# A change to a kernel

A Trainium2 kernel in Tile for eight cores. Each change is traced through the code before it is run; then its result is given, and at the end why.

## The inputs

From the reference program:

~~~python
kernel_name = 'mk_recurrent_d1_jaxref_r8_4fe92c'
~~~

The reference program's inputs, by name, type and shape, before any split over the cores:

~~~text
L0_attn_x: bfloat16 [8, 512, 128]
L0_attn_uv_w: bfloat16 [128, 256]
L0_attn_o_w: bfloat16 [128, 128]
L0_attn_rpe_pos_w: bfloat16 [1, 32]
L0_attn_rpe_ln_w: bfloat16 [3, 32]
L0_attn_rpe_ln_b: bfloat16 [3, 32]
L0_attn_rpe_fc_w: bfloat16 [3, 32, 32]
L0_attn_rpe_out_ln_w: bfloat16 [32]
L0_attn_rpe_out_ln_b: bfloat16 [32]
L0_attn_rpe_out_w: bfloat16 [32, 128]
L0_ffn_W1: bfloat16 [8, 128, 512]
L0_ffn_b1: bfloat16 [8, 512]
L0_ffn_W2: bfloat16 [8, 512, 128]
L0_ffn_b2: bfloat16 [8, 128]
L0_ffn_Wr: bfloat16 [128, 8]
L0_ffn_br: bfloat16 [8]
L0_ffn_gamma: bfloat16 [128]
L0_ffn_beta: bfloat16 [128]
~~~

## The kernel

This version passes the check below.

~~~python
import ml_dtypes
import numpy as np
import concourse.bass as bass
from concourse import mybir
from concourse.libnrt import PhysicalAddress
from concourse.replica_groups import get_dma_mask_from_physical, logical_to_physical_core_id
F32 = mybir.dt.float32
BF = mybir.dt.bfloat16
U32 = mybir.dt.uint32
AF = mybir.ActivationFunctionType
ALU = mybir.AluOpType
AX = mybir.AxisListType
ET = mybir.EngineType
EPS = 1e-5
def input_shard_spec():
    return {"L0_attn_x": (("core_a", "core_b", "hbm"), None, None)}
def _tables():
    idx = (4 * np.arange(128)[None, :] + np.arange(4)[:, None]).reshape(-1)
    k = idx.astype(np.float64) + 0.5
    def cs(rows):
        ang = 2 * np.pi * np.outer(rows, k) / 1024.0
        t = np.stack([np.cos(ang), np.sin(ang)], 1)
        t = t.reshape(4, 128, 2, 512).transpose(1, 0, 2, 3)
        return np.ascontiguousarray(t).astype(ml_dtypes.bfloat16)
    half = cs(idx + 0.5)
    whole = cs(idx.astype(np.float64))
    whole = np.ascontiguousarray(whole.reshape(128, 4, 2, 2, 256).transpose(3, 0, 1, 2, 4))
    q = np.arange(128)
    pack = np.zeros((128, 64 + 24 + 8), np.float32)
    pack[:, :64] = np.eye(128).astype(ml_dtypes.bfloat16).view(np.float32)
    for r in range(8):
        p = 4 * q + r // 2
        pos = p if r % 2 == 0 else -(p + 1)
        pack[:, 64 + 3 * r] = pos
        pack[:, 65 + 3 * r] = pos.astype(np.float64) ** 2
        pack[:, 66 + 3 * r] = np.where(np.abs(pos) < 512, 0.99 ** np.abs(pos) / 1024.0, 0.0)
    pack[:, 88:96] = np.arange(8)[None, :]
    return half, whole, pack
def kernel(tc, ins, outs):
    nc = tc.nc
    out = outs[0]
    half_np, whole_np, pack_np = _tables()
    half_d = nc.inline_tensor(half_np, name="dft_half")
    whole_d = nc.inline_tensor(whole_np, name="dft_whole")
    pack_d = nc.inline_tensor(pack_np, name="const_pack")
    x = ins["L0_attn_x"]
    V, A, G, T, S = nc.vector, nc.scalar, nc.gpsimd, nc.tensor, nc.sync
    with (
        tc.sbuf_pool(name="sb", bufs=1) as sb,
        tc.psum_pool(name="ps", bufs=1) as ps,
        tc.manual_schedule(engines={ET.PE, ET.Activation, ET.DVE, ET.Pool, ET.SP}),
    ):
        def st_(shape, dt, name):
            return sb.tile(shape, dt, name=name)
        def pt(shape, dt, name, tag):
            return ps.tile(shape, dt, name=name, tag=tag)
        xt = st_([128, 4, 128], BF, "xt")
        S.dma_start(out=xt[:], in_=x[0].rearrange("(p c) d -> p c d", p=128))
        pack = st_([128, 96], F32, "pack")
        S.dma_start(out=pack[:], in_=pack_d[:, :])
        wrow = st_([128, 32], BF, "wrow")
        S.dma_start(out=wrow[:], in_=ins["L0_attn_rpe_pos_w"][:, :].to_broadcast([128, 32]))
        wr = st_([128, 8], BF, "wr")
        S.dma_start(out=wr[:], in_=ins["L0_ffn_Wr"][:, :])
        uvw = st_([128, 256], BF, "uvw")
        S.dma_start(out=uvw[:], in_=ins["L0_attn_uv_w"][:, :])
        whole = [st_([128, 4, 2, 256], BF, f"whole{i}") for i in range(2)]
        half = st_([128, 4, 2, 512], BF, "half")
        b1all = st_([128, 8, 4], BF, "b1all")
        S.dma_start(out=b1all[:], in_=ins["L0_ffn_b1"][:, :].rearrange("e (p c) -> p e c", c=4))
        for i in range(2):
            S.dma_start(out=whole[i][:], in_=whole_d[i])
        fcw = st_([32, 3, 32], BF, "fcw")
        A.dma_start(out=fcw[:], in_=ins["L0_attn_rpe_fc_w"][:, :, :].rearrange("l f g -> f l g"))
        roww = st_([32, 128], BF, "roww")
        A.dma_start(out=roww[:], in_=ins["L0_attn_rpe_out_w"][:, :])
        A.preload_act_table(AF.Sqrt)
        zero_row = st_([128, 512], BF, "zero_row")
        V.memset(zero_row[:], 0.0)
        br = st_([1, 8], BF, "br")
        G.dma_start(out=br[:], in_=ins["L0_ffn_br"][:].rearrange("(o e) -> o e", o=1))
        lnp = st_([32, 8], BF, "lnp")
        with nc.allow_non_contiguous_dma(reason="small"):
            G.dma_start(out=lnp[:, 0:3], in_=ins["L0_attn_rpe_ln_w"][:, :].rearrange("l f -> f l"))
            G.dma_start(out=lnp[:, 4:7], in_=ins["L0_attn_rpe_ln_b"][:, :].rearrange("l f -> f l"))
            G.dma_start(out=lnp[:, 3:4], in_=ins["L0_attn_rpe_out_ln_w"][:].rearrange("(f o) -> f o", o=1))
            G.dma_start(out=lnp[:, 7:8], in_=ins["L0_attn_rpe_out_ln_b"][:].rearrange("(f o) -> f o", o=1))
        mhalf = st_([128, 4], F32, "mhalf")
        G.memset(mhalf[:], -0.5)
        eps = st_([128, 1], F32, "eps")
        V.memset(eps[:], EPS)
        ones_bf = st_([128, 128], BF, "ones_bf")
        V.memset(ones_bf[:], 1.0)
        pid = V.partition_id()
        ident = pack[:, 0:64].bitcast(BF)
        iota8 = pack[:, 88:96]
        wu = pt([128, 512], F32, "wu", "b5")
        def fill(n, w=512):
            for _ in range(n):
                T.matmul(wu[:, 0:w], lhsT=zero_row[:, 0:128], rhs=zero_row[:, 0:w], start=True, stop=True)
        fill(9)
        cs_ps = pt([128, 8], F32, "cs_ps", "b6")
        T.matmul(cs_ps[:], lhsT=ones_bf[:], rhs=wr[:], start=True, stop=True)
        st = st_([128, 4, 6], F32, "st")
        mv = st_([128, 4, 2], F32, "mv")
        for c in range(4):
            V.bn_stats(st[:, c], xt[:, c])
        for c in range(4):
            V.bn_aggr(mv[:, c], st[:, c])
        sd = st_([128, 4], F32, "sd")
        A.activation(sd[:], mv[:, :, 1], AF.Sqrt, bias=eps[:, 0:1])
        A.preload_act_table(AF.Silu)
        tab = st_([128, 3], F32, "tab")
        V.tensor_copy(tab[:], pack[:, bass.ds(pid * 3 + 64, 3)])
        wst = st_([128, 6], F32, "wst")
        wmv = st_([128, 2], F32, "wmv")
        V.bn_stats(wst[:], wrow[:])
        fs = st_([32, 3], F32, "fs")
        V.reduce_sum(fs[:], fcw[:], axis=AX.X)
        V.bn_aggr(wmv[:], wst[:])
        rr = [st_([128, 1], F32, f"rr{i}") for i in range(4)]
        ve = [st_([128, 1], F32, f"ve{i}") for i in range(4)]
        rn = st_([128, 2, 4], F32, "rn")
        hl = st_([128, 2, 4], BF, "hl")
        V.reciprocal(rn[:, 0], sd[:])
        with nc.allow_low_precision(reason="high part; the low part holds the rest"):
            V.reciprocal(hl[:, 0], sd[:])
        V.tensor_scalar(ve[0][:], tab[:, 1:2], wmv[:, 1:2], EPS, ALU.mult, ALU.add)
        G.tensor_tensor(rr[0][:], ve[0][:], mhalf[:, 0:1], ALU.pow)
        V.tensor_sub(hl[:, 1], rn[:, 0], hl[:, 0])
        V.scalar_tensor_tensor(rn[:, 1], mv[:, :, 0], -1.0, rn[:, 0], ALU.mult, ALU.mult)
        m_ps = pt([128, 1], F32, "m_ps", "b7")
        for z in range(2):
            for c in range(4):
                T.matmul(m_ps[:], lhsT=xt[:, c], rhs=hl[:, z, c : c + 1], start=(z + c == 0), stop=(z + c == 4))
        wrc = st_([128, 8], F32, "wrc")
        V.tensor_scalar(wrc[:], wr[:], 1.0 / 512.0, None, ALU.mult)
        fn = st_([32, 3], F32, "fn")
        V.tensor_scalar(fn[:], fs[:], -1.0 / 32.0, None, ALU.mult)
        wrf = st_([128, 8], F32, "wrf")
        V.scalar_tensor_tensor(wrf[:], cs_ps[:], -1.0 / 65536.0, wrc[:], ALU.mult, ALU.add)
        wc = st_([128, 32], F32, "wc")
        hn = [st_([128, 32], BF, f"hn{i}") for i in range(4)]
        V.tensor_scalar(wc[:], wrow[:], wmv[:, 0:1], tab[:, 0:1], ALU.subtract, ALU.mult)
        fcc = st_([32, 3, 32], BF, "fcc")
        V.tensor_scalar(fcc[:, 0], fcw[:, 0], fn[:, 0:1], None, ALU.add)
        xn = st_([128, 4, 128], BF, "xn")
        def norm_v(c):
            V.tensor_scalar(xn[:, c], xt[:, c], rn[:, 0, c : c + 1], rn[:, 1, c : c + 1], ALU.mult, ALU.add)
        def norm_a(c):
            A.activation(xn[:, c], xt[:, c], AF.Identity, scale=rn[:, 0, c : c + 1], bias=rn[:, 1, c : c + 1])
        mb = st_([128, 1], F32, "mb")
        V.tensor_copy(mb[:], m_ps[:])
        fill(1)
        lg_ps = pt([128, 8], F32, "lg_ps", "b7")
        T.matmul(lg_ps[:], lhsT=mb[:].to_broadcast([128, 128]), rhs=wrf[:], start=True, stop=False)
        T.matmul(lg_ps[:], lhsT=ones_bf[0:1, :], rhs=br[:], start=False, stop=True)
        norm_v(0)
        norm_a(2)
        norm_a(3)
        V.tensor_scalar(hn[0][:], wc[:], rr[0][:, 0:1], None, ALU.mult)
        xnT_ps = pt([128, 4, 128], BF, "xnT_ps", "b1")
        hT0 = pt([32, 128], BF, "hT0", "b0")
        T.transpose(xnT_ps[:, 0], xn[:, 0], ident)
        T.transpose(hT0[:], hn[0][:], ident)
        T.transpose(xnT_ps[:, 2], xn[:, 2], ident)
        norm_v(1)
        ls = st_([128, 8], F32, "ls")
        V.max(ls[:], lg_ps[:])
        T.transpose(xnT_ps[:, 1], xn[:, 1], ident)
        lnf = st_([32, 8], F32, "lnf")
        V.tensor_copy(lnf[:], lnp[:])
        ix = st_([128, 8], U32, "ix")
        V.max_index(ix[:], ls[:], lg_ps[:])
        T.transpose(xnT_ps[:, 3], xn[:, 3], ident)
        fill(2)
        a = [st_([32, 128], BF, f"a{i}") for i in range(4)]
        A.activation(a[0][:], hT0[:], AF.Silu, scale=lnf[:, 0:1], bias=lnf[:, 4:5])
        w1 = [st_([128, 512], BF, f"w1_{k}") for k in range(2)]
        w2 = [st_([128, 4, 128], BF, f"w2_{k}") for k in range(2)]
        b2 = [st_([1, 128], BF, f"b2_{k}") for k in range(2)]
        ev = []
        for k in range(2):
            e = S.value_load(ix[0:1, k : k + 1], min_val=0, max_val=7)
            ev.append(e)
            S.dma_start(out=w1[k][:], in_=ins["L0_ffn_W1"][bass.ds(e, 1), :, :].rearrange("e d f -> (e d) f"))
        for k in range(2):
            S.dma_start(out=w2[k][:], in_=ins["L0_ffn_W2"][bass.ds(ev[k], 1), :, :].rearrange("e (p c) d -> (e p) c d", p=128))
        for k in range(2):
            S.dma_start(out=b2[k][:], in_=ins["L0_ffn_b2"][bass.ds(ev[k], 1), :])
        for i in range(2):
            S.dma_start(out=half[:, 2 * i : 2 * i + 2], in_=half_d[:, 2 * i : 2 * i + 2])
        ow = st_([128, 128], BF, "ow")
        S.dma_start(out=ow[:], in_=ins["L0_attn_o_w"][:, :])
        gam = st_([128, 128], BF, "gam")
        bet = st_([128, 128], BF, "bet")
        S.dma_start(out=gam[:], in_=ins["L0_ffn_gamma"][:].rearrange("(o e) -> o e", o=1).to_broadcast([128, 128]))
        S.dma_start(out=bet[:], in_=ins["L0_ffn_beta"][:].rearrange("(o e) -> o e", o=1).to_broadcast([128, 128]))
        xnT = st_([128, 4, 128], BF, "xnT")
        xnT_f = xnT[:].rearrange("d c t -> d (c t)")
        V.tensor_copy(xnT[:], xnT_ps[:])
        def rpe_mm(i):
            h = pt([128, 32], F32, f"h{i + 1}", "b0")
            T.matmul(h[:], lhsT=a[i][:], rhs=fcc[:, i], start=True, stop=True)
            return h
        scr = st_([128, 32], F32, "scr")
        hb = [st_([128, 32], F32, f"hb{i}") for i in range(4)]
        def rpe_stat(i, h):
            V.tensor_copy(hb[i][:], h[:])
            V.tensor_tensor_reduce(scr[:], h[:], hb[i][:], 1.0 / 32.0, EPS, ALU.mult, ALU.add, ve[i][:])
            G.tensor_tensor(rr[i][:], ve[i][:], mhalf[:, 0:1], ALU.pow)
        def rpe_norm(i):
            V.tensor_scalar(hn[i][:], hb[i][:], rr[i][:, 0:1], None, ALU.mult)
        def rpe_t(i, tag):
            t = pt([32, 128], BF, f"hT{i}{tag}", tag)
            T.transpose(t[:], hn[i][:], ident)
            return t
        def rpe_tanh(i, t, t2):
            th = st_([32, 128], F32, f"rth{i}")
            z = st_([32, 128], F32, f"rz{i}")
            V.tensor_scalar(z[:], t[:], lnf[:, i : i + 1], lnf[:, 4 + i : 5 + i], ALU.mult, ALU.add)
            A.activation(th[:], t2[:], AF.Tanh, scale=lnh[:, i : i + 1], bias=lnh[:, 4 + i : 5 + i])
            V.scalar_tensor_tensor(a[i][:], th[:], 1.0, z[:], ALU.add, ALU.mult)
        h1 = rpe_mm(0)
        rpe_stat(1, h1)
        v_ps = pt([128, 4, 128], F32, "v_ps", "b1")
        for c in range(4):
            T.matmul(v_ps[:, c], lhsT=xnT[:, c], rhs=uvw[:, 128:256], start=True, stop=True)
        u_ps = pt([128, 512], F32, "u_ps", "b2")
        T.matmul(u_ps[:], lhsT=uvw[:, 0:128], rhs=xnT_f, start=True, stop=True)
        fill(1)
        v = st_([128, 4, 128], BF, "v")
        uT = st_([128, 512], BF, "uT")
        A.activation(v[:], v_ps[:], AF.Silu)
        vp = [pt([128, 2, 2, 128], F32, f"vp{i}", f"b{3 + i}") for i in range(2)]
        vh = [st_([128, 2, 2, 128], BF, f"vh{i}") for i in range(2)]
        vs = [st_([128, 2, 2, 128], BF, f"vs{i}") for i in range(2)]
        def vfwd(i, kc):
            for t in range(2):
                for c in range(4):
                    T.matmul(vp[i][:, t, kc], lhsT=whole[i][:, c, t, kc * 128 : kc * 128 + 128], rhs=v[:, c], start=(c == 0), stop=(c == 3))
        nmax = st_([128, 1], F32, "nmax")
        V.tensor_scalar(nmax[:], ls[:, 0:1], -0.5, None, ALU.mult)
        lnh = st_([32, 8], F32, "lnh")
        V.tensor_scalar(lnh[:], lnf[:], 0.5, None, ALU.mult)
        ixf = st_([128, 2], F32, "ixf")
        V.tensor_copy(ixf[:], ix[:, 0:2])
        V.tensor_scalar(fcc[:, 1], fcw[:, 1], fn[:, 1:2], None, ALU.add)
        oh = st_([128, 2, 8], F32, "oh")
        V.tensor_tensor(oh[:], ixf[:].unsqueeze(2).to_broadcast([128, 2, 8]), iota8.unsqueeze(1).to_broadcast([128, 2, 8]), ALU.is_equal)
        rpe_norm(1)
        V.tensor_scalar(fcc[:, 2], fcw[:, 2], fn[:, 2:3], 0.5, ALU.add, ALU.mult)
        t1 = rpe_t(1, "b0")
        A.activation(a[1][:], t1[:], AF.Silu, scale=lnf[:, 1:2], bias=lnf[:, 5:6])
        vfwd(0, 0)
        b1m = st_([128, 2, 4, 8], F32, "b1m")
        b1s = st_([128, 2, 4], F32, "b1s")
        b1v = b1all[:].rearrange("p e c -> p c e")
        for k in range(2):
            V.tensor_tensor(b1m[:, k], b1v, oh[:, k].unsqueeze(1).to_broadcast([128, 4, 8]), ALU.mult)
        V.reduce_sum(b1s[:], b1m[:], axis=AX.X)
        h2 = rpe_mm(1)
        rt = st_([128, 8], F32, "rt")
        A.activation(rt[:], ls[:], AF.Tanh, scale=0.5, bias=nmax[:, 0:1])
        A.activation(uT[:], u_ps[:], AF.Silu)
        A.preload_act_table(AF.Gelu)
        rpe_stat(2, h2)
        vfwd(0, 1)
        vfwd(1, 0)
        vfwd(1, 1)
        ra = st_([128, 8], F32, "ra")
        V.tensor_scalar(ra[:], rt[:], -1.0, 1.0, ALU.mult, ALU.add)
        rq = st_([128, 8], F32, "rq")
        V.reciprocal(rq[:], ra[:])
        zs = st_([128, 1], F32, "zs")
        V.reduce_sum(zs[:], rq[:], axis=AX.X)
        rpe_norm(2)
        zz = st_([128, 1], F32, "zz")
        V.tensor_scalar(zz[:], zs[:], -4.0, None, ALU.add)
        rz = st_([128, 1], F32, "rz")
        V.reciprocal(rz[:], zz[:])
        g_ps = pt([128, 4, 128], F32, "g_ps", "b7")
        T.matmul(g_ps[:].rearrange("p c d -> p (c d)"), lhsT=zero_row[:, 0:128], rhs=zero_row[:], start=True, stop=False)
        t2 = rpe_t(2, "b0")
        t2b = rpe_t(2, "b1")
        for c in range(4):
            T.matmul(g_ps[:, c], lhsT=xnT[:, c], rhs=ident, start=False, stop=False)
        rpe_tanh(2, t2, t2b)
        dd = st_([128, 1], F32, "dd")
        V.tensor_scalar(dd[:], rq[:, 1:2], -1.0, rz[:, 0:1], ALU.add, ALU.mult)
        th = st_([128, 1], F32, "th")
        w2s = [st_([128, 4, 128], BF, f"w2s_{k}") for k in range(2)]
        hs = {}
        def up(k, f):
            h_ps = pt([128, 512], F32, f"hp_{k}_{f}", f"b{5 + f % 2}")
            T.matmul(h_ps[:], lhsT=w1[k][:].rearrange("d (p c) -> d c p", c=4)[:, f], rhs=xnT_f, start=True, stop=True)
            h = st_([128, 4, 128], BF, f"h_{k}_{f}")
            A.activation(h[:].rearrange("p c t -> p (c t)"), h_ps[:], AF.Gelu, bias=b1s[:, k, f : f + 1])
            hs[k, f] = h
        def down(k, f, stop=False):
            for c in range(4):
                T.matmul(g_ps[:, c], lhsT=hs[k, f][:, c], rhs=w2s[k][:, f], start=False, stop=stop and c == 3)
        up(0, 0)
        A.activation(th[:], dd[:], AF.Tanh, scale=0.5)
        up(0, 1)
        h3 = rpe_mm(2)
        rpe_stat(3, h3)
        tw = st_([128, 2], F32, "tw")
        V.tensor_scalar(tw[:, 0:1], th[:], -0.5, 0.5, ALU.mult, ALU.add)
        V.tensor_scalar(tw[:, 1:2], th[:], 0.5, 0.5, ALU.mult, ALU.add)
        V.tensor_scalar(w2s[0][:], w2[0][:], tw[:, 0:1], None, ALU.mult)
        rpe_norm(3)
        up(0, 2)
        down(0, 0)
        up(0, 3)
        t3 = rpe_t(3, "b0")
        t3b = rpe_t(3, "b1")
        rpe_tanh(3, t3, t3b)
        down(0, 1)
        up(1, 0)
        down(0, 2)
        tt_ps = pt([128, 128], F32, "tt_ps", "b0")
        T.matmul(tt_ps[:], lhsT=a[3][:], rhs=roww[:], start=True, stop=True)
        tmine = st_([128, 128], BF, "tmine")
        V.tensor_scalar(tmine[:], tt_ps[:], tab[:, 2:3], None, ALU.mult)
        tall = st_([128, 8, 128], BF, "tall")
        with tc.collective(replica_groups=[list(range(8))], shared_outs=[tall[:]], sems=1) as cc:
            inc = cc.remote_dma_broadcast_einops(tall[:], tmine[:], remote_sem=cc.sems[0], repeat="R p f -> S p R f")
            cc.wait_inc(cc.sems[0], inc, acquire=[tall[:]])
        V.tensor_scalar(w2s[1][:], w2[1][:], tw[:, 1:2], None, ALU.mult)
        V.tensor_copy(vh[0][:], vp[0][:])
        V.tensor_copy(vh[1][:], vp[1][:])
        bt = st_([1, 128], F32, "bt")
        V.tensor_scalar(bt[:], b2[0][:], tw[0:1, 0:1], None, ALU.mult)
        for i in range(2):
            for t in range(2):
                V.tensor_copy(vs[i][:, t], vh[i][:, 1 - t])
        bc = st_([1, 128], BF, "bc")
        V.scalar_tensor_tensor(bc[:], b2[1][:], tw[0:1, 1:2], bt[:], ALU.mult, ALU.add)
        up(1, 1)
        down(0, 3)
        up(1, 2)
        down(1, 0)
        up(1, 3)
        down(1, 1)
        T.matmul(g_ps[:], lhsT=ones_bf[0:1, :], rhs=bc[:].unsqueeze(1).to_broadcast([1, 4, 128]), start=False, stop=False)
        down(1, 2)
        down(1, 3, stop=True)
        A.preload_act_table(AF.Silu)
        tv = tall[:].rearrange("p (c s) d -> p c s d", s=2)
        ceo = st_([128, 2, 4, 128], BF, "ceo")
        V.tensor_add(ceo[:, 0], tv[:, :, 0], tv[:, :, 1])
        V.tensor_sub(ceo[:, 1], tv[:, :, 0], tv[:, :, 1])
        ap_ = [pt([128, 2, 2, 128], F32, f"ap{i}", f"b{1 + i}") for i in range(2)]
        ah = [st_([128, 2, 2, 128], BF, f"ah{i}") for i in range(2)]
        for i in range(2):
            for t in range(2):
                for kc in range(2):
                    kk = 2 * i + kc
                    for c in range(4):
                        T.matmul(ap_[i][:, t, kc], lhsT=half[:, c, t, kk * 128 : kk * 128 + 128], rhs=ceo[:, t, c], start=(c == 0), stop=(c == 3))
        gst = st_([128, 4, 6], F32, "gst")
        gmv = st_([128, 4, 2], F32, "gmv")
        gr = st_([128, 4], F32, "gr")
        gv = st_([128, 4], F32, "gv")
        gnb = st_([128, 4], F32, "gnb")
        gn = st_([128, 4, 128], BF, "gn")
        gm = st_([128, 4, 128], BF, "gm")
        gb = st_([128, 4, 128], BF, "gb")
        gs = st_([128, 4, 128], BF, "gs")
        for j in range(2):
            w = slice(2 * j, 2 * j + 2)
            for c in (2 * j, 2 * j + 1):
                V.bn_stats(gst[:, c], g_ps[:, c])
            for c in (2 * j, 2 * j + 1):
                V.bn_aggr(gmv[:, c], gst[:, c])
            V.tensor_scalar(gv[:, w], gmv[:, w, 1], EPS, None, ALU.add)
            G.tensor_tensor(gr[:, w], gv[:, w], mhalf[:, 0:2], ALU.pow)
        yh = [st_([128, 2, 2, 128], BF, f"yh{i}") for i in range(2)]
        y_ps = [pt([128, 256], F32, f"y_ps{j}", f"b{3 + j}") for j in range(2)]
        def products(i):
            P = st_([128, 2, 2, 128], BF, f"P{i}")
            Q = st_([128, 2, 2, 128], BF, f"Q{i}")
            V.tensor_mul(P[:], vh[i][:], ah[i][:])
            V.tensor_mul(Q[:], vs[i][:], ah[i][:])
            V.tensor_sub(yh[i][:, 0], P[:, 0], P[:, 1])
            V.tensor_add(yh[i][:, 1], Q[:, 0], Q[:, 1])
        def inverse(i, j):
            for t in range(2):
                for kc in range(2):
                    T.matmul(y_ps[j][:], lhsT=yh[i][:, t, kc], rhs=half[:, 2 * i + kc, t, 256 * j : 256 * j + 256], start=(i + kc + t == 0), stop=(i + kc + t == 3))
        def gate(j):
            w = slice(2 * j, 2 * j + 2)
            for c in (2 * j, 2 * j + 1):
                A.activation(gn[:, c], g_ps[:, c], AF.Identity, scale=gr[:, c : c + 1], bias=gnb[:, c : c + 1])
            G.tensor_mul(gm[:, w], gn[:, w], gam[:].unsqueeze(1).to_broadcast([128, 2, 128]))
            G.tensor_add(gb[:, w], gm[:, w], bet[:].unsqueeze(1).to_broadcast([128, 2, 128]))
        A.copy(ah[0][:], ap_[0][:])
        products(0)
        V.scalar_tensor_tensor(gnb[:], gmv[:, :, 0], -1.0, gr[:], ALU.mult, ALU.mult)
        A.copy(ah[1][:], ap_[1][:])
        gate(0)
        gate(1)
        for j in range(2):
            A.activation(gs[:, 2 * j : 2 * j + 2], gb[:, 2 * j : 2 * j + 2], AF.Silu)
        inverse(0, 0)
        inverse(0, 1)
        products(1)
        inverse(1, 0)
        inverse(1, 1)
        zT = [st_([128, 256], BF, f"zT{j}") for j in range(2)]
        o = [st_([128, 2, 128], BF, f"o{j}") for j in range(2)]
        sg = [st_([128, 2, 128], BF, f"sg{j}") for j in range(2)]
        sp = [pt([128, 2, 128], F32, f"s_ps{j}", f"b{5 + j}") for j in range(2)]
        V.tensor_mul(zT[0][:], y_ps[0][:], uT[:, 0:256])
        V.tensor_mul(zT[1][:], y_ps[1][:], uT[:, 256:512])
        for j in range(2):
            for c in range(2):
                T.matmul(sp[j][:, c], lhsT=zT[j][:, c * 128 : c * 128 + 128], rhs=ow[:], start=True, stop=True)
        V.tensor_mul(sg[0][:], sp[0][:], gs[:, 0:2])
        V.tensor_mul(sg[1][:], sp[1][:], gs[:, 2:4])
        for j in range(2):
            V.tensor_add(o[j][:], sg[j][:], xt[:, 2 * j : 2 * j + 2])
        oall = [st_([128, 8, 256], BF, f"oall{j}") for j in range(2)]
        groups = [(1, 2, 3), (4, 5, 6, 7)]
        with tc.collective(replica_groups=[list(range(8))], shared_outs=[oall[0][:], oall[1][:]], sems=4) as cc:
            for arm in tc.SwitchCoreId([ET.Pool, ET.SP], n=256):
                base = arm.logical - arm.logical % 8
                rank = arm.logical % 8
                phys = [logical_to_physical_core_id(base + r, arm.node_id_4, trn_type="TRN2") for r in range(8)]
                masks = [get_dma_mask_from_physical(p, phys[0]) for p in phys]
                dst = PhysicalAddress.from_phys(phys[0])
                of = [o[j][:].rearrange("p c d -> p (c d)") for j in range(2)]
                if rank == 0:
                    cc.wait_entry_barrier(synchronizes=[oall[0][:], oall[1][:]])
                    for j in range(2):
                        S.dma_start(out=out[0].rearrange("(p c) d -> p (c d)", p=128)[:, 256 * j : 256 * j + 256], in_=of[j])
                        for q, rs in enumerate(groups):
                            cc.wait_inc(cc.sems[2 * j + q], sum(bin(masks[r]).count("1") for r in rs), acquire=[oall[j][:, rs[0] : rs[-1] + 1]])
                            S.dma_start(
                                out=out[rs[0] : rs[-1] + 1].rearrange("r (p c) d -> p r (c d)", p=128)[:, :, 256 * j : 256 * j + 256],
                                in_=oall[j][:, rs[0] : rs[-1] + 1],
                            )
                else:
                    q = 0 if rank < 4 else 1
                    for j in range(2):
                        cc.remote_dma(oall[j][:, rank], of[j], remote_sem=cc.sems[2 * j + q], pid=dst.pnc, routing_id=arm.pa.rid, dma_engine_mask=masks[rank])
~~~

## The check

Each version is built for the chip and then run in the instruction-level simulator with its race detector on. The run must end, and the outputs must be finite and agree with the reference within bounds. A version can fail by a data race, a semaphore race, a deadlock, NaN or inf, wrong values, a read of memory that it has not written, or a refusal by the build. The simulator fills memory that was never written with NaN and refuses most reads of bytes that still belong to an earlier tile. Tile gives a tile its slot at its first write; tiles of one tag take their slots in the order in which the code first writes them, while other ready work may be reordered; a deadlock over slots is found when the kernel is built. The race detector takes semaphore waits and drains, with what follows from them, as order. Queue order serves between TensorE's matmuls and transposes, except in the row-tile case below; on another engine it does not order a compute instruction's write after an earlier compute instruction's read, whatever the distance. It also counts as data races, when nothing orders them, two engines on one PSUM bank and 32-partition quadrant, reads included; two matmuls from different row tiles of one tiling mode into one bank and quadrant; and two Pool instructions in which different Q7 cores both read or both write the same 16 partitions, the cores being counted from each operand's start partition. A wait on an engine's compute instruction covers its earlier compute instructions. Most reads of SBUF or PSUM bytes last written under another tensor's name are refused, padding included.

## Change 1, to the kernel above

~~~diff
--- before.py
+++ after.py
@@ -232,6 +232,24 @@
         v = st_([128, 4, 128], BF, "v")
         uT = st_([128, 512], BF, "uT")
         A.activation(v[:], v_ps[:], AF.Silu)
+        A.activation(uT[:], u_ps[:], AF.Silu)
+        w2s = [st_([128, 4, 128], BF, f"w2s_{k}") for k in range(2)]
+        b1s = st_([128, 2, 4], F32, "b1s")
+        hs = {}
+        def up_mm(k, f):
+            h_ps = pt([128, 512], F32, f"hp_{k}_{f}", f"b{5 + f % 2}")
+            T.matmul(h_ps[:], lhsT=w1[k][:].rearrange("d (p c) -> d c p", c=4)[:, f], rhs=xnT_f, start=True, stop=True)
+            hs[k, f] = h_ps
+        def up_act(k, f):
+            h = st_([128, 4, 128], BF, f"h_{k}_{f}")
+            A.activation(h[:].rearrange("p c t -> p (c t)"), hs[k, f][:], AF.Gelu, bias=b1s[:, k, f : f + 1])
+            hs[k, f] = h
+        def up(k, f):
+            up_mm(k, f)
+            up_act(k, f)
+        def down(k, f, stop=False):
+            for c in range(4):
+                T.matmul(g_ps[:, c], lhsT=hs[k, f][:, c], rhs=w2s[k][:, f], start=False, stop=stop and c == 3)
         vp = [pt([128, 2, 2, 128], F32, f"vp{i}", f"b{3 + i}") for i in range(2)]
         vh = [st_([128, 2, 2, 128], BF, f"vh{i}") for i in range(2)]
         vs = [st_([128, 2, 2, 128], BF, f"vs{i}") for i in range(2)]
@@ -254,7 +272,6 @@
         A.activation(a[1][:], t1[:], AF.Silu, scale=lnf[:, 1:2], bias=lnf[:, 5:6])
         vfwd(0, 0)
         b1m = st_([128, 2, 4, 8], F32, "b1m")
-        b1s = st_([128, 2, 4], F32, "b1s")
         b1v = b1all[:].rearrange("p e c -> p c e")
         for k in range(2):
             V.tensor_tensor(b1m[:, k], b1v, oh[:, k].unsqueeze(1).to_broadcast([128, 4, 8]), ALU.mult)
@@ -262,12 +279,11 @@
         h2 = rpe_mm(1)
         rt = st_([128, 8], F32, "rt")
         A.activation(rt[:], ls[:], AF.Tanh, scale=0.5, bias=nmax[:, 0:1])
-        A.activation(uT[:], u_ps[:], AF.Silu)
         A.preload_act_table(AF.Gelu)
         rpe_stat(2, h2)
         vfwd(0, 1)
         vfwd(1, 0)
-        vfwd(1, 1)
+        up_mm(0, 0)
         ra = st_([128, 8], F32, "ra")
         V.tensor_scalar(ra[:], rt[:], -1.0, 1.0, ALU.mult, ALU.add)
         rq = st_([128, 8], F32, "rq")
@@ -279,64 +295,54 @@
         V.tensor_scalar(zz[:], zs[:], -4.0, None, ALU.add)
         rz = st_([128, 1], F32, "rz")
         V.reciprocal(rz[:], zz[:])
-        g_ps = pt([128, 4, 128], F32, "g_ps", "b7")
-        T.matmul(g_ps[:].rearrange("p c d -> p (c d)"), lhsT=zero_row[:, 0:128], rhs=zero_row[:], start=True, stop=False)
+        up_act(0, 0)
         t2 = rpe_t(2, "b0")
         t2b = rpe_t(2, "b1")
-        for c in range(4):
-            T.matmul(g_ps[:, c], lhsT=xnT[:, c], rhs=ident, start=False, stop=False)
+        vfwd(1, 1)
         rpe_tanh(2, t2, t2b)
+        g_ps = pt([128, 4, 128], F32, "g_ps", "b7")
         dd = st_([128, 1], F32, "dd")
         V.tensor_scalar(dd[:], rq[:, 1:2], -1.0, rz[:, 0:1], ALU.add, ALU.mult)
         th = st_([128, 1], F32, "th")
-        w2s = [st_([128, 4, 128], BF, f"w2s_{k}") for k in range(2)]
-        hs = {}
-        def up(k, f):
-            h_ps = pt([128, 512], F32, f"hp_{k}_{f}", f"b{5 + f % 2}")
-            T.matmul(h_ps[:], lhsT=w1[k][:].rearrange("d (p c) -> d c p", c=4)[:, f], rhs=xnT_f, start=True, stop=True)
-            h = st_([128, 4, 128], BF, f"h_{k}_{f}")
-            A.activation(h[:].rearrange("p c t -> p (c t)"), h_ps[:], AF.Gelu, bias=b1s[:, k, f : f + 1])
-            hs[k, f] = h
-        def down(k, f, stop=False):
-            for c in range(4):
-                T.matmul(g_ps[:, c], lhsT=hs[k, f][:, c], rhs=w2s[k][:, f], start=False, stop=stop and c == 3)
-        up(0, 0)
+        T.matmul(g_ps[:].rearrange("p c d -> p (c d)"), lhsT=zero_row[:, 0:128], rhs=zero_row[:], start=True, stop=False)
         A.activation(th[:], dd[:], AF.Tanh, scale=0.5)
         up(0, 1)
         h3 = rpe_mm(2)
         rpe_stat(3, h3)
+        for c in range(4):
+            T.matmul(g_ps[:, c], lhsT=xnT[:, c], rhs=ident, start=False, stop=False)
         tw = st_([128, 2], F32, "tw")
         V.tensor_scalar(tw[:, 0:1], th[:], -0.5, 0.5, ALU.mult, ALU.add)
         V.tensor_scalar(tw[:, 1:2], th[:], 0.5, 0.5, ALU.mult, ALU.add)
         V.tensor_scalar(w2s[0][:], w2[0][:], tw[:, 0:1], None, ALU.mult)
+        bt = st_([1, 128], F32, "bt")
+        V.tensor_scalar(bt[:], b2[0][:], tw[0:1, 0:1], None, ALU.mult)
         rpe_norm(3)
         up(0, 2)
         down(0, 0)
         up(0, 3)
         t3 = rpe_t(3, "b0")
         t3b = rpe_t(3, "b1")
+        bc = st_([1, 128], BF, "bc")
+        V.scalar_tensor_tensor(bc[:], b2[1][:], tw[0:1, 1:2], bt[:], ALU.mult, ALU.add)
         rpe_tanh(3, t3, t3b)
         down(0, 1)
         up(1, 0)
         down(0, 2)
         tt_ps = pt([128, 128], F32, "tt_ps", "b0")
         T.matmul(tt_ps[:], lhsT=a[3][:], rhs=roww[:], start=True, stop=True)
+        V.tensor_scalar(w2s[1][:], w2[1][:], tw[:, 1:2], None, ALU.mult)
         tmine = st_([128, 128], BF, "tmine")
         V.tensor_scalar(tmine[:], tt_ps[:], tab[:, 2:3], None, ALU.mult)
         tall = st_([128, 8, 128], BF, "tall")
         with tc.collective(replica_groups=[list(range(8))], shared_outs=[tall[:]], sems=1) as cc:
             inc = cc.remote_dma_broadcast_einops(tall[:], tmine[:], remote_sem=cc.sems[0], repeat="R p f -> S p R f")
             cc.wait_inc(cc.sems[0], inc, acquire=[tall[:]])
-        V.tensor_scalar(w2s[1][:], w2[1][:], tw[:, 1:2], None, ALU.mult)
         V.tensor_copy(vh[0][:], vp[0][:])
         V.tensor_copy(vh[1][:], vp[1][:])
-        bt = st_([1, 128], F32, "bt")
-        V.tensor_scalar(bt[:], b2[0][:], tw[0:1, 0:1], None, ALU.mult)
         for i in range(2):
             for t in range(2):
                 V.tensor_copy(vs[i][:, t], vh[i][:, 1 - t])
-        bc = st_([1, 128], BF, "bc")
-        V.scalar_tensor_tensor(bc[:], b2[1][:], tw[0:1, 1:2], bt[:], ALU.mult, ALU.add)
         up(1, 1)
         down(0, 3)
         up(1, 2)
@@ -393,13 +399,16 @@
             w = slice(2 * j, 2 * j + 2)
             for c in (2 * j, 2 * j + 1):
                 A.activation(gn[:, c], g_ps[:, c], AF.Identity, scale=gr[:, c : c + 1], bias=gnb[:, c : c + 1])
-            G.tensor_mul(gm[:, w], gn[:, w], gam[:].unsqueeze(1).to_broadcast([128, 2, 128]))
-            G.tensor_add(gb[:, w], gm[:, w], bet[:].unsqueeze(1).to_broadcast([128, 2, 128]))
+        def affine(E, j):
+            w = slice(2 * j, 2 * j + 2)
+            E.tensor_mul(gm[:, w], gn[:, w], gam[:].unsqueeze(1).to_broadcast([128, 2, 128]))
+            E.tensor_add(gb[:, w], gm[:, w], bet[:].unsqueeze(1).to_broadcast([128, 2, 128]))
         A.copy(ah[0][:], ap_[0][:])
         products(0)
         V.scalar_tensor_tensor(gnb[:], gmv[:, :, 0], -1.0, gr[:], ALU.mult, ALU.mult)
         A.copy(ah[1][:], ap_[1][:])
         gate(0)
+        affine(G, 0)
         gate(1)
         for j in range(2):
             A.activation(gs[:, 2 * j : 2 * j + 2], gb[:, 2 * j : 2 * j + 2], AF.Silu)
@@ -412,14 +421,14 @@
         o = [st_([128, 2, 128], BF, f"o{j}") for j in range(2)]
         sg = [st_([128, 2, 128], BF, f"sg{j}") for j in range(2)]
         sp = [pt([128, 2, 128], F32, f"s_ps{j}", f"b{5 + j}") for j in range(2)]
+        affine(V, 1)
         V.tensor_mul(zT[0][:], y_ps[0][:], uT[:, 0:256])
         V.tensor_mul(zT[1][:], y_ps[1][:], uT[:, 256:512])
         for j in range(2):
             for c in range(2):
                 T.matmul(sp[j][:, c], lhsT=zT[j][:, c * 128 : c * 128 + 128], rhs=ow[:], start=True, stop=True)
-        V.tensor_mul(sg[0][:], sp[0][:], gs[:, 0:2])
-        V.tensor_mul(sg[1][:], sp[1][:], gs[:, 2:4])
         for j in range(2):
+            V.tensor_mul(sg[j][:], sp[j][:], gs[:, 2 * j : 2 * j + 2])
             V.tensor_add(o[j][:], sg[j][:], xt[:, 2 * j : 2 * j + 2])
         oall = [st_([128, 8, 256], BF, f"oall{j}") for j in range(2)]
         groups = [(1, 2, 3), (4, 5, 6, 7)]
~~~

### Trace

1. The diff, hunk by hunk.
 - Hunk 1: the ACT write of `uT` from `u_ps` (b2) moves up. `w2s`, `b1s`, `hs` and `down` move up. `up` is split into `up_mm` (PE, b5/b6) and `up_act` (ACT).
 - Hunk 2: the old `b1s` line goes.
 - Hunk 3: the old `uT` activation goes. `vfwd(1, 1)` (b4) gives its place to `up_mm(0, 0)` (b5).
 - Hunk 4: `up_act(0, 0)` comes before `t2`. `vfwd(1, 1)` comes after `t2b`. The zero matmul into `g_ps` (b7) and its identity matmuls come later. `bt`, `bc` and `w2s[1]` move up on Vector.
 - Hunk 5: the two Pool operations of `gate` become `affine(E, j)`. `affine(G, 0)` stands between `gate(0)` and `gate(1)`.
 - Hunk 6: `affine(V, 1)` stands after the `sp` tiles. The `sg`/`o` operations interleave per j.

2. `uT` early. Its input is written by `T.matmul(u_ps[:], lhsT=uvw[:, 0:128], rhs=xnT_f, ...)`, ahead of it in the text. ACT then runs `v`, `uT`, `a[1]`, `rt`. Could PE need something from a later ACT instruction before it writes `u_ps`? The matmul needs only `uvw` and `xnT`, the latter from a Vector copy. It closes there. b2's next tile is `ap1`, much later, so an earlier release only helps.

3. The split `up`. `up_mm` stores the PSUM tile with `hs[k, f] = h_ps`; `up_act` reads `hs[k, f][:]` and then replaces it with the SBUF tile `h`. For (0,0), `down(0, 0)` is called after `up_act(0, 0)`, so it sees the SBUF tile. For the other pairs `up` calls both in turn. `g_ps` inside `down` is a closure name, bound by `g_ps = pt(...)` before the first call.

4. Slots of b5 and b6. The order of first writes on b5 is `wu`, `hp_0_0`, `hp_0_2`, `hp_1_0`, `hp_1_2`, `s_ps0`. The last `fill(1)` stands before `up_mm(0, 0)`, so `wu` has no later access. `hp_0_2` waits for `up_act(0, 0)`, which needs `b1s[:, 0, 0:1]`. Who writes that before the read? `V.reduce_sum(b1s[:], b1m[:], axis=AX.X)` stands earlier in the text, before `rpe_mm(1)`. The Vector work in front of it waits on no Gelu. b6 runs `cs_ps`, `hp_0_1`, `hp_0_3`, `hp_1_1`, `hp_1_3`, `s_ps1`, each with its one reader before the next writer.

5. Could PE and ACT wait on each other around `t2`? PE order is `vfwd(0, 1)`, `vfwd(1, 0)`, `up_mm(0, 0)`, `t2` (b0), `t2b` (b1), `vfwd(1, 1)`, zero matmul, `up(0, 1)`. ACT order is `rt`, Gelu preload, `up_act(0, 0)`, the Tanh of `rpe_tanh(2)`, `th`, `up_act(0, 1)`. `up_act(0, 0)` needs only the already issued matmul and `b1s`. `t2` needs `rpe_norm(2)` on Vector, whose predecessors include `ra`, waiting for `rt`, which is in front of the Gelu. All arrows point forward. b1 passes from `v_ps` to the second `t2` tile after ACT's read into `v`.

6. `vfwd(1, 1)` late. It opens groups in `vp[1]` (b4) with `start=(c == 0)` after the groups of `vfwd(1, 0)` are complete. The Trainium skill's PSUM page says that a first-flag matmul clears status bits, not data. The finished kc=0 sums therefore keep their values, and the reader `V.tensor_copy(vh[1][:], vp[1][:])` is later.

7. `g_ps`. The zero matmul has `start=True` over all 512 columns, then `up(0, 1)` and `rpe_mm(2)` write other banks, then the identity matmuls accumulate with `start=False`. No other first-flag matmul touches b7 in between: `hp_0_1` is b6 and `h3` is b0. `lg_ps`, the earlier b7 tile, was last read by `V.max_index`, far earlier. The first `down(0, 0)` follows the identity matmuls.

8. The moved Vector work. `bt` reads `b2[0]`, loaded on the SP queue, and `tw[0:1, 0:1]`, written two lines above. `bc` reads `b2[1]`, `tw[0:1, 1:2]` and `bt`. `w2s[1]` reads `w2[1]` and `tw`, and is first used in `down(1, 0)`. The SP loads depend only on `ix`. These close.

9. `affine(G, 0)`. It reads `gn[:, 0:2]`, written by `gate(0)` on ACT, and writes `gm[:, 0:2]` and `gb[:, 0:2]`. All operands are SBUF, legal for Pool, and start at partition 0, so each core stays on its own partitions. Its `gam` and `bet` were loaded by SP.

10. `affine(V, 1)`: who writes `gb[:, 2:4]` before its first read? The text after the change reads, in order:
 `gate(0)`, `affine(G, 0)`, `gate(1)`,
 `for j in range(2): A.activation(gs[:, 2 * j : 2 * j + 2], gb[:, 2 * j : 2 * j + 2], AF.Silu)`,
 the inverses and `products(1)`, the `zT`/`o`/`sg`/`sp` tiles, `affine(V, 1)`.
 Trip j=0 reads `gb[:, 0:2]`, written by `affine(G, 0)`. Trip j=1 reads `gb[:, 2:4]`. `gate(1)` no longer holds the multiply and add, since those two lines were removed from it; it writes only `gn[:, 2:4]`. The only write of `gb[:, 2:4]` is the `E.tensor_add(gb[:, w], ...)` of `affine(V, 1)`, further down.

11. Could the order still be repaired? Tile derives its dependences from the order of the text, so the j=1 Silu has no earlier writer, and the Vector write becomes a write after that read, which must wait for it. So the loop is not moved behind `affine(V, 1)`. There is no cycle, since Silu waits for nothing on Vector there. There is no race, since the write is ordered after the read. The read is therefore early on every schedule.

12. What the read meets. `gb` has its own name in a pool with `bufs=1` and got its slot from `affine(G, 0)`, which wrote columns 0:2 only. Columns 2:4, 256 bf16 values per partition, have no earlier write under that name. They are unwritten bytes, filled with NaN. If they went on, `gs[:, 2:4]` would be NaN, then `sg[1]`, `o[1]` and half of every output.

13. The last hunk's interleaving of `sg[j]` and `o[j]` changes order only. Each `o[j]` reads the `sg[j]` just above it, and both follow the `sp[j]` matmuls.

14. Weighing. Steps 2 to 9 and 13 leave no failure; the PSUM slots and accumulation groups hold. Step 10 is certain on every schedule: the ACT Silu of the second half reads `gb[:, 2:4]` before anything has written it. The forecast is a failure by a read of never-written memory. NaN in the output would be the same fault's later symptom, and is the second choice if the simulator reports only the value.

Verdict before the run: it reads memory that it has not written, or goes out of bounds (chance of passing: 2 in 100).

### Result

The version read memory that it had not written, or went out of bounds.

~~~text
concourse.bass_interp.WorkerFailure: Worker process crashed during simulation: 1 (exit code 1), 2 (exit code 1), 3 (exit code 1), 4 (exit code 1), 5 (exit code 1), 6 (exit code 1), 7 (exit code 1), 8 (exit code 1)
Worker 1 raised RuntimeError: Attempt to read data for sbuf tensor gb_556 (id: 121) accessed memory that's uninitialized
(The other workers' errors are in this exception's `raised`, and on stderr.)
~~~

## Trying a fix

Step 10 found this fault: the `gb_556` of the message is the tile `gb`, whose columns 2:4 the j=1 Silu reads before `affine(V, 1)` writes them. Moving the Silu loop below that call supplies the write and leaves each engine's own instruction order unchanged.

~~~diff
--- before.py
+++ after.py
@@ -411,6 +411,4 @@
         affine(G, 0)
         gate(1)
-        for j in range(2):
-            A.activation(gs[:, 2 * j : 2 * j + 2], gb[:, 2 * j : 2 * j + 2], AF.Silu)
         inverse(0, 0)
         inverse(0, 1)
@@ -423,4 +421,6 @@
         sp = [pt([128, 2, 128], F32, f"s_ps{j}", f"b{5 + j}") for j in range(2)]
         affine(V, 1)
+        for j in range(2):
+            A.activation(gs[:, 2 * j : 2 * j + 2], gb[:, 2 * j : 2 * j + 2], AF.Silu)
         V.tensor_mul(zT[0][:], y_ps[0][:], uT[:, 0:256])
         V.tensor_mul(zT[1][:], y_ps[1][:], uT[:, 256:512])
~~~

Both Silu reads now follow their writers, Pool for j=0 and Vector for j=1, and both stand before the `sg` reads of `gs`. `affine(V, 1)` waits for `gate(1)`, which waits only for earlier Vector work, so no cycle arises. No tile or byte is added. The remaining risk is a fault that the crash hid in the moved matmuls or Vector work; steps 2 to 9 give none. Chance of passing: 92 in 100.

The patched version passed the check.

The run confirms the patched version under the check; it was not run on a chip. It cures the fault: both Silu reads now stand after the writes they need, and it gives up no part of the change, since no other ACT instruction stood between the loop's two places. The forecast's "which waits only for earlier Vector work" is false: `gate(1)` also needs `gr` from Pool and `g_ps` from TensorE, both issued earlier, so there is still no cycle.

## Why change 1 failed

Tile's dependences follow the order of the text: a read waits only for writes that stand above it, and a write that stands below it must wait for the read instead. Before the change, `gate(1)` itself wrote the second half of `gb` ahead of the Silu loop. A chip would be harmed too: nothing would make the Silu follow its producer, so leftover bytes would reach `o[1]` through `gs[:, 2:4]` and `sg[1]` (not run).

The trace in hindsight. Steps 10 to 12 decided it, and they hold. One detail in step 8 is false and changes nothing: `tw[:, 0:1]` is written four lines above the line that computes `bt`, not two. Recounted, the unwritten columns hold 2 × 128 = 256 bf16 values per partition, as step 12 says. Step 14's second choice, NaN in the output, is settled: the read itself is refused. The patched version keeps the rest of the change, so the doubts closed in steps 2 to 9 and 13, the PSUM slots and `hs` among them, end in a pass by the check.

To carry over. When a helper is split and one call of its second half is moved later, check each reader of its output, trip by trip, for a slice whose writer now stands below the read.
